# A change to a kernel

A Trainium2 kernel in raw Bass. Each change is traced through the code before it is run; then its result is given, and at the end why.

## The inputs

From the reference program:

~~~python
kernel_name = 'mk_vit_tower_d1_tok_img256_r4_7facf1'
~~~

The reference program's inputs, by name, type and shape:

~~~text
x: float32 [64, 64, 64, 3]
L0_tok_fc0_w: float32 [3, 32]
L0_tok_fc0_b: float32 [32]
L0_tok_sw0: float32 [32, 32, 20, 20]
L0_tok_cw0: float32 [32, 32]
L0_tok_cb0: float32 [32]
L0_tok_sw1: float32 [32, 32, 20, 20]
L0_tok_cw1: float32 [32, 32]
L0_tok_cb1: float32 [32]
L0_tok_sw2: float32 [32, 32, 20, 20]
L0_tok_cw2: float32 [32, 32]
L0_tok_cb2: float32 [32]
L0_tok_sw3: float32 [32, 32, 20, 20]
L0_tok_cw3: float32 [32, 32]
L0_tok_cb3: float32 [32]
L0_tok_fc1_w: float32 [32, 64]
L0_tok_fc1_b: float32 [64]
L0_tok_fc2_w: float32 [64, 1]
L0_tok_fc2_b: float32 [1]
L0_attn_Wq: float32 [64, 64]
L0_attn_bq: float32 [64]
L0_attn_Wk: float32 [64, 64]
L0_attn_bk: float32 [64]
L0_attn_Wv: float32 [64, 64]
L0_attn_bv: float32 [64]
L0_attn_Wo: float32 [64, 64]
L0_attn_bo: float32 [64]
L0_ffn_gate_w: float32 [64, 16]
L0_ffn_gate_b: float32 [16]
L0_ffn_w1: float32 [16, 64, 128]
L0_ffn_b1: float32 [16, 128]
L0_ffn_w2: float32 [16, 128, 64]
L0_ffn_b2: float32 [16, 64]
L0_ffn_gamma: float32 [64]
L0_ffn_beta: float32 [64]
~~~

## The kernel

This version passes the check below. Parts that the changes do not touch are left out, as marked.

~~~python
import numpy as np
import concourse.bass as bass
from concourse import mybir
from contextlib import ExitStack
# ... lines 5 to 10 stand in the diff
SPEC = KHH * MODES * 2
MIXN = 10
MIXS = KHH * MODES // MIXN
MF = MIXN * 2 * GI
F1F = 64
TOK, D, E, F = IMAGES * H, 64, 16, 128
# ... lines 17 to 25 left out
def dft_constants():
    k, w, h = np.arange(MODES), np.arange(W), np.arange(H)
    ang_w = 2 * np.pi * np.outer(w, k) / W
    ang_h = 2 * np.pi * np.outer(h, k) / H
    cw, sw, chh, shh = np.cos(ang_w), np.sin(ang_w), np.cos(ang_h), np.sin(ang_h)
    fh = np.zeros((2, H, 2, 2, KHP))
    ih = np.zeros((2, 2, KHP, 2, H))
    for a in range(2):
        fh[a, :, a, 0, :MODES], fh[a, :, a, 1, :MODES] = chh, -shh
        ih[a, 0, :MODES, a, :], ih[a, 1, :MODES, a, :] = chh.T, -shh.T
    fw = np.zeros((2, 2, WL, MODES, 2))
    iw = np.zeros((2 * MODES, 2, 2, WL))
    twice = np.where(k == 0, 1.0, 2.0)[:, None]
    for a in range(2):
        c, s = cw[a * WL:(a + 1) * WL], sw[a * WL:(a + 1) * WL]
        fw[a, 0, :, :, 0], fw[a, 1, :, :, 0] = c, s
        fw[a, 0, :, :, 1], fw[a, 1, :, :, 1] = -s, c
        iw[0::2, a, 0], iw[1::2, a, 0] = twice * c.T, -twice * s.T
        iw[0::2, a, 1], iw[1::2, a, 1] = twice * s.T, twice * c.T
    iw3 = np.concatenate([iw.reshape(40, 128)] * 3 + [np.zeros((8, 128))])
# ... lines 46 to 52 stand in the diff
    with ExitStack() as ctx:
        def sb(name, shape, dt=f32):
            return ctx.enter_context(nc.sbuf_tensor(name, shape, dt))
        def sem(name):
            return ctx.enter_context(nc.semaphore(name))
        stored_b = sb("stored_b", [128, GI, 1024])
        spec = sb("spec", [128, KHH * MODES, 2, GI])
        mix_slot = [sb(f"mix_slot{u}", [128, MIXN, 128]) for u in range(2)]
        stage_b = [sb(f"stage_b{u}", [128, 8, 128]) for u in range(2)]
        stage_t = sb("stage_t", [128, KHH, 3, 40], f32r)
        pix = sb("pix", [128, 8, C, 4])
        y_sb = sb("y_sb", [128, KHP, C])
        u_sb = sb("u_sb", [128, 8, C, 4])
        tt_sb = sb("tt_sb", [120, MODES, C], f32r)
        inv_w3 = sb("inv_w3", [120, 128], f32r)
        consts = sb("consts", [128, 554])
        fwd_h, inv_h, inv_w = consts[:, 0:128], consts[:, 128:256], consts[0:120, 256:384]
        in_low, in_high = consts[0:120, 552:553], consts[0:120, 553:554]
        ident, fwd_w = consts[:, 384:512], consts[:, 512:552]
# ... lines 72 to 80 stand in the diff
        fc2b_sb = sb("fc2b_sb", [8, 1])
# ... lines 82 to 104 stand in the diff
        block = ctx.enter_context(nc.Block())
        def image_loop(eng, body):
            body(0, None, 0, True, False)
            with eng.Fori(0, (GI - 2) // 2) as p:
# ... lines 109 to 136 stand in the diff
                with sp.Fori(0, steps // 2 - 1) as p:
                    for u in range(2):
                        load_mix(p * 2 + 2 + u, u, g * steps + p * 2 + 1 + u)
                with sp.Fori(0, GI // 2) as p:
                    for u in range(2):
                        m = g * GI + p * 2 + u
                        after(sp, dve_h, m + 1)
                        sp.dma_start(h_dram[ds(m, 1)].rearrange("m (r c) h -> (m r) (c h)", r=8),
                                     h_row[:, u, :]).then_inc(st_h[u], 16)
            for u in range(2):
# ... lines 147 to 157 stand in the diff
                        gp.sem_inc(passed, 1)
                        gp.tensor_copy(stage_b[u][:, :, :].rearrange("p a b -> p (a b)"),
                                       stored_b[:, ds(i, 1), :].rearrange("p a b -> p (a b)")).then_inc(pool_b, 1)
                    stage(0, 0, None)
                    stage(1, 1, None)
                    with gp.Fori(0, GI // 2 - 1) as p:
                        for u in range(2):
                            stage(p * 2 + 2 + u, u, xbase + p * 2 + u + 1)
        @block.tensor
# ... lines 167 to 174 stand in the diff
                for b in range(8):
                    src = pix[:, b, :, :].rearrange("p c w -> p (c w)")
                    last = pe.transpose(t_ps[:, b // 4, (b % 4) * 128:(b % 4 + 1) * 128], src, ident)
                last.then_inc(pe_bt, 1)
            def forward_h(f):
                after(pe, dve_s, f)
                for a in range(2):
                    last = mm(y_ps[:, a, :], fwd_h, a_flat[:, a, :], start=True, stop=True)
                last.then_inc(pe_y, 1)
            def forward_w(f):
                after(pe, dve_y, f + 1)
                y = y_sb[:, :, :].rearrange("p k c -> p (k c)")
                for k in range(KHH):
                    last = mm(s_ps[:, k * 40:(k + 1) * 40], y[:, k * 128:(k + 1) * 128], fwd_w, start=True, stop=True)
                last.then_inc(pe_s, 1)
            def transpose_spec(v, n_before):
                after(pe, dve_t, v + 1)
                after(pe, act_b, n_before)
                pe.sem_inc(passed, 1)
                for k in range(KHH):
                    last = pe.transpose(t_ps[0:120, k // 4, (k % 4) * 128:(k % 4 + 1) * 128],
                                        stage_t[:, k, :, :].rearrange("p a b -> p (a b)").bitcast(f32), ident)
                last.then_inc(pe_tt, 1)
            def inverse_w(v):
                after(pe, dve_tt, v + 1)
                after(pe, dve_u, v)
                t = tt_sb[:, :, :].rearrange("p k o -> p (k o)")
                mm(u_ps[:, 0, :], inv_w3[:, :], t[:, 0:512], start=True, stop=True)
                mm(u_ps[:, 1, 0:128], inv_w3[:, :], t[:, 512:640], start=True, stop=True).then_inc(pe_u, 1)
            def conv_inverse_h(layer, u, v):
                after(pe, pool_b, v + 1)
                after(pe, dve_u, v + 1)
                wc = conv_sb[:, ds(layer, 1), :].rearrange("p a b -> p (a b)")
                uf = u_sb[:, :, :, :].rearrange("p (a b) o w -> p a (b o w)", a=2)
                for a in range(2):
                    mm(x_ps[:, a, :], inv_h, uf[:, a, :], start=True, stop=False, skip_group_check=True)
# ... lines 211 to 229 stand in the diff
                        done = gl * (MIXS // 2) + p
                        pe.wait_ge(ld_mix[u], done * 16 + 16)
                        after(pe, (dve_mix, act_mix)[u], done)
                        for m in range(MIXN):
                            src = spec[:, ds((p * 2 + u) * MIXN + m, 1), :, :].rearrange("p a r i -> p (a r i)")
                            for k in range(2):
                                o = dst[k][0:64].rearrange("p a b -> p (a b)")[:, m * 2 * GI:(m + 1) * 2 * GI]
                                last = mm(o, mix_slot[u][:, m, k * 64:(k + 1) * 64], src, start=True, stop=True)
                        last.then_inc(pe_mix, 1)
                done = (gl + 1) * (MIXS // 2)
# ... lines 240 to 282 stand in the diff
                        after(pe, act_g, m * 4 + c - 1)
                    mm(y_ps[:, c % 2, :], fc1_sb[:, c % 2, :], b_last[:, (c // 2) * 512:(c // 2 + 1) * 512],
                       start=True, stop=True).then_inc(pe_fc1, 1)
                def fc2(m, c):
                    after(pe, act_g, m * 4 + c + 1)
                    mm(h_ps, fc2_sb[:, c, :], g_sb[:, c % 2, :], start=c == 0, stop=c == 3).then_inc(pe_fc2, 1)
                def head(m, n, pixels, between):
                    after(pe, act_b, n + 1)
                    fc1(m, 0)
                    fc1(m, 1)
                    between()
                    after(pe, act_pix, pixels)
                    fc2(m, 0)
                    fc1(m, 2)
                    fc2(m, 1)
                    fc1(m, 3)
# ... lines 299 to 318 stand in the diff
            pix_f = pix[:, :, :, :].rearrange("p a c w -> p (a c w)")
            x_f = x_ps.rearrange("p a b -> p (a b)")
            t_f = t_ps.rearrange("p a b -> p (a b)")
            def to_pixels(n, func):
                after(act, pe_x, n + 1)
                after(act, pe_bt, n)
                act.activation(pix_f, x_f, func).then_inc(act_pix, 1)
            def store_b(n, dst):
# ... lines 327 to 340 stand in the diff
                        after(act, pe_mix, gl * MIXS + p * 2 + 2)
                        for k, src in enumerate((t_ps, u_ps)):
                            dst = spec[k * 64:(k + 1) * 64, ds((p * 2 + 1) * MIXN, MIXN), :, :].rearrange("p m r i -> p (m r i)")
                            last = act.activation(dst, src[0:64].rearrange("p a b -> p (a b)")[:, 0:MF], ACT.Copy)
                        last.then_inc(act_mix, 1)
# ... lines 346 to 354 stand in the diff
                    for c in range(4):
                        after(act, pe_fc1, m * 4 + c + 1)
# ... lines 357 to 363 stand in the diff
                    store_b(n, b_last)
                image_loop(act, last_pass)
                head(g * GI + GI - 1)
# ... lines 367 to 376 stand in the diff
            dve.tensor_copy(rounded, inv_w).then_inc(inv_w_cut, 1)
            dve.wait_ge(inv_w_cut, 1)
            dve.tensor_tensor(rest, inv_w, rounded.bitcast(f32), ALU.subtract).then_inc(inv_w_cut, 1)
            dve.wait_ge(inv_w_cut, 2)
            dve.tensor_scalar(low, rest, in_low, None, ALU.mult).then_inc(inv_w_cut, 1)
            dve.wait_ge(inv_w_cut, 3)
            dve.scalar_tensor_tensor(inv_w3[:, :], rounded.bitcast(f32), in_high, low, ALU.mult, ALU.add).then_inc(inv_w_cut, 1)
            dve.wait_ge(inv_w_cut, 4)
            def stage_spec(v, i):
                after(dve, pe_tt, v)
                src = spec[:, :, :, ds(i, 1)].rearrange("p (a k) r c -> p a (k r c)", a=KHH)
                for part in (0, 2):
                    dve.tensor_copy(stage_t[:, :, part, :], src).then_inc(dve_high, 1)
                after(dve, dve_high, 2 * v + 2)
                dve.tensor_tensor(stage_t[:, :, 1, :], src, stage_t[:, :, 0, :].bitcast(f32), ALU.subtract).then_inc(dve_t, 1)
            def copy_tt(v):
                after(dve, pe_tt, v + 1)
                after(dve, pe_u, v)
                dve.tensor_copy(tt_sb[:, :, :].rearrange("p k o -> p (k o)"),
                                t_ps[0:120].rearrange("p a b -> p (a b)")[:, 0:640]).then_inc(dve_tt, 1)
            def turn_u(v, n):
                after(dve, pe_u, v + 1)
                after(dve, pe_x, n)
                src = u_ps.rearrange("p a (k o) -> p o (a k)", o=C)
                dve.transpose(u_sb[:, :, :, :].rearrange("p b o w -> p o b w"), src).then_inc(dve_u, 1)
            def turn_y(f):
                after(dve, pe_y, f + 1)
                after(dve, pe_s, f)
                src = y_ps.rearrange("p a (b c w) -> p c (a b) w", b=4, w=4)
                dve.transpose(y_sb[:, :, :].rearrange("p k c -> p c k"), src).then_inc(dve_y, 1)
            def keep_spec(f, i):
# ... lines 408 to 428 stand in the diff
                        after(dve, pe_mix, gl * MIXS + p * 2 + 1)
                        for k, src in enumerate((x_ps, y_ps)):
                            dst = spec[k * 64:(k + 1) * 64, ds((p * 2) * MIXN, MIXN), :, :].rearrange("p m r i -> p (m r i)")
                            last = dve.tensor_copy(dst, src[0:64].rearrange("p a b -> p (a b)")[:, 0:MF])
                        last.then_inc(dve_mix, 1)
                    after(dve, dve_mix, (gl + 1) * (MIXS // 2))
                    mode0 = spec[0:C, 0, 0, :]
                    dve.tensor_tensor(mode0, mode0, convb_sb[:, ds(layer, 1)].to_broadcast([C, GI]), ALU.add).then_inc(dve_cb, 1)
                    after(dve, dve_cb, gl + 2)
# ... lines 438 to 447 stand in the diff
                            copy_tt(v0 + i + 1)
# ... lines 449 to 463 stand in the diff
                    dve.tensor_scalar(h_row[:, u, :], h_ps, fc2b_sb[:, :], None, ALU.add).then_inc(dve_h, 1)
                def last_pass(i, prev, u, first, last):
# ... lines 466 to 472 stand in the diff
                keep_h(g * GI + GI - 1, (GI - 1) % 2)
def attention_and_experts(nc, h_dram, attn_w, moe_w1, moe_b1, moe_w2, moe_b2, gate_w, gate_b, selector, eye,
                          column_order, ln_gb, out):
    f32, f32r, u32 = mybir.dt.float32, mybir.dt.float32r, mybir.dt.uint32
    ALU, ACT, AX = mybir.AluOpType, mybir.ActivationFunctionType, mybir.AxisListType
    ds = bass.ds
    with ExitStack() as ctx:
        def sb(name, shape, dt=f32):
            return ctx.enter_context(nc.sbuf_tensor(name, shape, dt))
        def sem(name):
            return ctx.enter_context(nc.semaphore(name))
# ... lines 484 to 521 left out
        ident = sb("ident", [128, 128])
# ... lines 523 to 537 left out
        ld_attn, ld_moe, ld_tok = sem("ld_attn"), sem("ld_moe"), sem("ld_tok")
        st_out = sem("st_out")
        weights_cut, tail_init = sem("weights_cut"), sem("tail_init")
        t_pe, t_act, t_dve = sem("t_pe"), sem("t_act"), sem("t_dve")
        up_done, relu_done, gated_done = sem("up_done"), sem("relu_done"), sem("gated_done")
        high_done, low_done, down_done = sem("high_done"), sem("low_done"), sem("down_done")
        counted = [st_out]
        tail_passed = sem("tail_passed")
# ... lines 546 to 554 left out
        def _(sp):
            for s in counted:
                sp.sem_inc(s, 1)
            def load(c):
                sp.dma_start(h_in[:, :].rearrange("w (b h) -> w b h", h=H),
                             h_dram[ds(c * (CH // H), CH // H)].rearrange("b w h -> w b h")).then_inc(ld_tok, 16)
            out_rows = out.rearrange("b h w -> (b h) w").rearrange("(c t p) w -> c p t w", t=CT, p=128)
            load(0)
            for dst, src in ((ident[:, :], eye), (order[:, :], column_order), (attn_sb[:, :], attn_w),
                             (gb_sb[:, :, :], ln_gb.rearrange("(o a) d -> o a d", o=1).to_broadcast([128, 2, D]))):
                sp.dma_start(dst, src).then_inc(ld_attn, 16)
            for dst, src in moe_loads:
                sp.dma_start(whole(dst), src).then_inc(ld_moe, 16)
            def store(c):
                sp.wait_ge(t_dve, STEPS["dve"] * (c + 1))
                sp.dma_start(out_rows[ds(c, 1)].rearrange("c p t w -> p (c t) w"), tok_o[:, :, :]).then_inc(st_out, 16)
            with sp.Fori(0, TOK // CH - 1) as c:
                sp.wait_ge(t_pe, c * STEPS["pe"] + 1)
# ... lines 573 to 575 left out
            sp.wait_ge(st_out, 1 + 16 * (TOK // CH))
        @block.gpsimd
        def _(gp):
            gp.iota(iota_u[:, :], pattern=[[1, E]], base=0, channel_multiplier=0).then_inc(tail_init, 1)
            gp.wait_ge(ld_moe, 16 * NMOE)
            gp.tensor_copy(whole(sel), whole(sel_raw)).then_inc(weights_cut, 1)
            gp.tensor_copy(b2_hl[:, 0, :], b2_raw[:, :]).then_inc(weights_cut, 1)
            gp.tensor_copy(whole(w1_h), whole(w1_raw)).then_inc(weights_cut, 1)
            gp.tensor_copy(w2_hl[:, :, 0, :], w2_raw[:, :, :]).then_inc(weights_cut, 1)
            gp.wait_ge(weights_cut, 4)
            gp.tensor_tensor(b2_hl[:, 1, :], b2_raw[:, :], b2_hl[:, 0, :].bitcast(f32), ALU.subtract).then_inc(weights_cut, 1)
            gp.tensor_tensor(whole(w1_l), whole(w1_raw), whole(w1_h).bitcast(f32), ALU.subtract).then_inc(weights_cut, 1)
# ... lines 588 to 590 left out
        def _(pe):
            mm = pe.matmul
            pe.wait_ge(ld_attn, 16 * NATTN)
            pe.wait_ge(tail_init, 4)
            with pe.Fori(0, TOK // CH) as c:
# ... lines 596 to 601 left out
                pe.sem_inc(tail_passed, 1)
# ... lines 603 to 607 left out
                pe.sem_inc(tail_passed, 1)
# ... lines 609 to 623 left out
                pe.sem_inc(tail_passed, 1)
# ... lines 625 to 661 left out
                def up(k):
# ... lines 663 to 672 left out
                    mm(bank[:, GATE_BANK[k % 3], :], sel[:, e, :], gate_t[:, toks], start=True, stop=True).then_inc(up_done, 1)
                def down(k):
# ... lines 675 to 683 left out
                    mm(z, w2, gated_l[k % 3][:, :], start=False, stop=e == E - 1).then_inc(down_done, 1)
# ... lines 685 to 696 left out
        def _(act):
            act.wait_ge(ld_moe, 16 * NMOE)
            with act.Fori(0, TOK // CH) as c:
# ... lines 700 to 708 left out
                act.activation(whole(tok_h), bank[:, 4, :], ACT.Copy).then_inc(t_act, 1)
                root("var1")
                when(t_pe, 2, npe)
                act.activation(xt[0:D, :], two(0, D), ACT.Copy).then_inc(t_act, 1)
                when(t_pe, 3, npe)
                act.activation(q_t[:, :], two(2, D), ACT.Copy).then_inc(t_act, 1)
                when(t_pe, 5, npe)
                act.activation(v_sb[:, :, :].rearrange("p (b t) d -> p b (t d)", b=2), bank[:, 6:8, 0:4 * 66],
                               ACT.Copy).then_inc(t_act, 1)
                when(t_dve, PLACE["sub"], nd)
                act.activation(whole(score), whole(score), ACT.Exp, scale=float(D) ** -0.5).then_inc(t_act, 1)
                when(t_pe, 7, npe)
                act.activation(whole(prob_t), two(2, 128), ACT.Copy).then_inc(t_act, 1)
                root("var2")
                when(t_pe, 10, npe)
                act.activation(x_hl[:, :], two(0, 128), ACT.Copy).then_inc(t_act, 1)
# ... lines 725 to 727 left out
                act.activation(gate_t[:, :], two(4, 2 * E), ACT.Copy).then_inc(t_act, 1)
# ... lines 729 to 734 left out
                def high(k):
# ... lines 736 to 738 left out
                    act.activation(gated_h[k % 3][:, :], gated[k % 3][:, :], ACT.Copy).then_inc(high_done, 1)
# ... lines 740 to 746 left out
                act.activation(z_sb[:, :], two(4, 128), ACT.Copy).then_inc(t_act, 1)
                root("var3")
        @block.vector
        def _(dve):
# ... lines 751 to 757 left out
            with dve.Fori(0, TOK // CH) as c:
                nd, npe, na, steps = STEPS["dve"], STEPS["pe"], STEPS["act"], EXPERT_STEPS
                count = [0]
                def step(ins, name=None, alone=False, settle=True):
# ... lines 762 to 767 left out
                    if alone:
                        dve.sem_inc(tail_passed, 1)
# ... lines 770 to 840 left out
                def low(k):
# ... lines 842 to 861 left out
def kernel(**inputs):
    import numpy as _np
    import concourse.bacc as _bacc
    from concourse import mybir as _mybir
    from concourse.bass_utils import run_bass_kernel_spmd as _run
    a = {k: _np.asarray(v) for k, v in inputs.items()}
# ... lines 868 to 874 stand in the diff
        sw = a[f"{tok}sw{l}"].reshape(C, C, KHH, 4, MODES)
        for q in range(4):
            mix[l, :, :, q, :, q, :] = sw[:, :, :, q, :].transpose(2, 3, 0, 1)
            conv[:, q, l, :, q] = a[f"{tok}cw{l}"].T
    mix = mix.reshape(LAYERS * MIXS, MIXN, 128, 128).transpose(0, 2, 1, 3).reshape(LAYERS * MIXS, 128, MIXN * 128)
    convb = _np.stack([a[f"{tok}cb{l}"] for l in range(LAYERS)], 1)
    fc0 = _np.zeros((97, 8, C, 4), f)
# ... lines 882 to 887 stand in the diff
            fc1[:, 2 * j + q, j, q, :] = a[tok + "fc1_w"]
    fc1b = _np.concatenate([a[tok + "fc1_b"]] * 2).reshape(128, 1)
    fc2 = _np.zeros((2, F1F, 4, 4, 2), f)
    for q in range(2):
        for c in range(4):
            fc2[q, :, c, c, q] = a[tok + "fc2_w"][:, 0]
    def below(w, b):
        return _np.concatenate([w, b.reshape(1, -1)], 0)
    wq, bq, wk, bk = a[at + "Wq"], a[at + "bq"], a[at + "Wk"], a[at + "bk"]
    attn = _np.concatenate([below(wq.T, bq), below(wk.T, bk), below(a[at + "Wv"].T, a[at + "bv"]),
                            below(wq[0:1].T, bq[0:1]), below(wk[0:1].T, bk[0:1]),
                            below(a[at + "Wo"].T, a[at + "bo"])], 1)
    w1 = a[ff + "w1"].transpose(1, 0, 2).reshape(D, E * F)
# ... lines 901 to 908 stand in the diff
        "gate_b": a[ff + "gate_b"].reshape(1, E), "selector": sel, "eye": _np.eye(128, dtype=f),
        "column_order": _np.eye(D, dtype=f).reshape(2, 2, 4, 4, D).transpose(1, 3, 2, 0, 4).reshape(D, D),
        "ln_gb": _np.stack([a[ff + "gamma"], a[ff + "beta"]]),
    }
    nc = _bacc.Bacc("TRN2", target_bir_lowering=False, num_devices=1)
    feed, args = {}, []
    for name, v in arrays.items():
        v = _np.ascontiguousarray(v)
        feed[f"in_{name}"] = v
# ... lines 918 to 924 stand in the diff
~~~

## The check

Each version is built for the chip and then run in the instruction-level simulator with its race detector on. The run must end, and the outputs must be finite and agree with the reference within bounds. A version can fail by a data race, a semaphore race, a deadlock, NaN or inf, wrong values, a read of memory that it has not written, or a refusal by the build. The simulator fills memory that was never written with NaN and refuses most reads of bytes that still belong to an earlier tile.

## Change 1, to the kernel above

~~~diff
--- before.py
+++ after.py
@@ -5,6 +5,8 @@
 IMAGES, H, W, C, MODES, LAYERS = 64, 64, 64, 32, 20, 4
 GROUPS = 2
 GI = IMAGES // GROUPS
+Q = 4
+QUADS = GI // Q
 WL = W // 2
 KH4, KHH = 4, MODES // 4
 KHP = 32
@@ -46,7 +48,7 @@
     row = np.arange(128)[:, None]
     parts = [fh.reshape(128, 128), ih.reshape(128, 128), iw3, np.eye(128), fw.reshape(128, 40), row // 40 == 2, row // 40 < 2]
     return (np.concatenate(parts, 1) * np.array([0.125] * 384 + [1.0] * 128 + [0.125] * 40 + [1.0] * 2)).astype(np.float32)
-def token_tower(nc, x, dft, mix_w, conv_w, conv_b, fc0_w, fc1_w, fc1_b, fc2_w, fc2_b, h_dram):
+def token_tower(nc, x_rows, x_cols, dft, mix_w, conv_w, conv_b, fc0_w, fc0_spec, fc1_w, fc1_b, fc2_w, fc2_b, h_dram):
     f32, f32r = mybir.dt.float32, mybir.dt.float32r
     ALU, ACT, AX = mybir.AluOpType, mybir.ActivationFunctionType, mybir.AxisListType
     ds = bass.ds
@@ -72,9 +74,6 @@
         conv_sb = sb("conv_sb", [128, LAYERS, 128])
         convb_raw = sb("convb_raw", [C, LAYERS])
         convb_sb = sb("convb_sb", [C, LAYERS])
-        x_in = [sb(f"x_in{u}", [128, 96]) for u in range(2)]
-        xt_sb = sb("xt_sb", [97, 128])
-        fc0_sb = sb("fc0_sb", [97, 1024])
         fc1_sb = sb("fc1_sb", [128, 2, 128])
         fc1b_sb = sb("fc1b_sb", [128, 1])
         fc2_sb = sb("fc2_sb", [128, 4, 8])
@@ -82,23 +81,35 @@
         h_row = sb("h_row", [8, 2, 512])
         b_last = y_sb[:, :, :].rearrange("p a b -> p (a b)")
         g_sb = sb("g_sb", [128, 2, 512])
+        stage_f = [s[:, :, :].rearrange("p a b -> p (a b)") for s in stage_b]
+        x_a = [s[:, 0:Q * 96] for s in stage_f]
+        x_b = [s[0:97, 512:1024] for s in stage_f]
+        fc0_sb = pix[0:97, :, :, :].rearrange("p a b c -> p (a b c)")
+        lift_sb = u_sb[0:97, :, :, :].rearrange("p a b c -> p (a b c)")
+        y_f = y_sb[:, :, :].rearrange("p a b -> p (a b)")
+        yx_sb = y_f[:, 0:KHP * 3 * Q]
+        sx_sb = y_f[0:97, 512:512 + 3 * 40]
         ps = ctx.enter_context(nc.psum_tensor("ps", [128, 8, 512], f32))
         x_ps, y_ps, u_ps, t_ps = ps[:, 0:2], ps[:, 2:4], ps[:, 4:6], ps[:, 6:8]
         s_ps = ps[:, 2, 0:SPEC]
+        yx_ps, sx_ps = ps[:, 2, 0:Q * 96], ps[:, 3, 0:3 * 40]
         h_ps = ps[0:8, 0, :]
         ld_const = sem("ld_const")
         init_done, inv_w_cut = sem("init_done"), sem("inv_w_cut")
         ld_x = [sem(f"ld_x{u}") for u in range(2)]
         ld_mix = [sem(f"ld_mix{u}") for u in range(2)]
-        pe_xt, pe_x, pe_bt, pe_y, pe_s = sem("pe_xt"), sem("pe_x"), sem("pe_bt"), sem("pe_y"), sem("pe_s")
+        pe_x, pe_bt, pe_y, pe_s = sem("pe_x"), sem("pe_bt"), sem("pe_y"), sem("pe_s")
         pe_tt, pe_u, pe_mix, pe_fc1, pe_fc2 = sem("pe_tt"), sem("pe_u"), sem("pe_mix"), sem("pe_fc1"), sem("pe_fc2")
         act_pix, act_b, act_mix, act_g = sem("act_pix"), sem("act_b"), sem("act_mix"), sem("act_g")
-        dve_xt, dve_tt, dve_u, dve_y = sem("dve_xt"), sem("dve_tt"), sem("dve_u"), sem("dve_y")
+        dve_tt, dve_u, dve_y = sem("dve_tt"), sem("dve_u"), sem("dve_y")
         dve_s, dve_mix, dve_cb, dve_h = sem("dve_s"), sem("dve_mix"), sem("dve_cb"), sem("dve_h")
+        ld_lift = sem("ld_lift")
+        pe_yx, pe_sx, pe_lift, pe_b0 = sem("pe_yx"), sem("pe_sx"), sem("pe_lift"), sem("pe_b0")
+        dve_yx, dve_sx, dve_lift, dve_bias, act_b0 = sem("dve_yx"), sem("dve_sx"), sem("dve_lift"), sem("dve_bias"), sem("act_b0")
         pool_b, dve_high, dve_t = sem("pool_b"), sem("dve_high"), sem("dve_t")
         st_h = [sem(f"st_h{u}") for u in range(2)]
-        counted = [pe_xt, pe_x, pe_bt, pe_y, pe_s, pe_tt, pe_u, pe_mix, pe_fc1, pe_fc2, act_pix, act_b, act_mix, act_g,
-                   dve_xt, dve_tt, dve_u, dve_y, dve_s, dve_mix, dve_cb, dve_h, pool_b, dve_high, dve_t, *st_h]
+        counted = [pe_yx, pe_sx, pe_lift, pe_b0, dve_yx, dve_sx, dve_lift, act_b0, pe_x, pe_bt, pe_y, pe_s, pe_tt, pe_u, pe_mix, pe_fc1, pe_fc2, act_pix, act_b, act_mix, act_g,
+                   dve_tt, dve_u, dve_y, dve_s, dve_mix, dve_cb, dve_h, pool_b, dve_high, dve_t, *st_h]
         passed = sem("passed")
         def after(eng, s, n):
             eng.wait_ge(s, n + 1)
@@ -109,28 +120,34 @@
                 for k in range(2):
                     body(p * 2 + (1 + k), p * 2 + k, (1 + k) % 2, False, False)
             body(GI - 1, GI - 2, (GI - 1) % 2, False, True)
-        NCONST = 9
+        NCONST = 7
         @block.sync
         def _(sp):
             for s in counted:
                 sp.sem_inc(s, 1)
-            for dst, src in ((consts[:, :], dft), (fc0_sb[:, :], fc0_w), (conv_sb[:, :, :], conv_w),
+            for dst, src in ((consts[:, :], dft), (conv_sb[:, :, :], conv_w),
                              (convb_raw[:, :], conv_b), (fc1_sb[:, :, :], fc1_w), (fc1b_sb[:, :], fc1_b),
                              (fc2_sb[:, :, :], fc2_w), (fc2b_sb[:, :], fc2_b.to_broadcast([8, 1]))):
                 sp.dma_start(dst, src).then_inc(ld_const, 16)
-            def load_x(g, i, u, free):
-                after(sp, pe_xt, free)
-                sp.dma_start(x_in[u][:, :], x[ds(g * GI + i, 1)].rearrange("b p f -> p (b f)")).then_inc(ld_x[u], 16)
+            def load_x(q, u, free):
+                after(sp, pe_lift, free)
+                sp.dma_start(x_a[u], x_rows[ds(q, 1)].rearrange("q p f -> p (q f)")).then_inc(ld_x[u], 16)
+                sp.dma_start(x_b[u], x_cols[ds(q, 1)].rearrange("q p f -> p (q f)")).then_inc(ld_x[u], 16)
             def load_mix(s, u, free):
                 after(sp, pe_mix, free)
                 sp.dma_start(mix_slot[u][:, :, :].rearrange("p m o -> p (m o)"),
                              mix_w[ds(s, 1)].rearrange("s p f -> p (s f)")).then_inc(ld_mix[u], 16)
             with sp.Fori(0, GROUPS) as g:
-                load_x(g, 0, 0, g * GI)
-                load_x(g, 1, 1, g * GI)
-                with sp.Fori(0, GI // 2 - 1) as p:
+                after(sp, pe_x, g * LAYERS * GI)
+                after(sp, pe_bt, g * LAYERS * GI)
+                q0 = g * QUADS
+                load_x(q0, 0, q0)
+                sp.dma_start(fc0_sb, fc0_w).then_inc(ld_lift, 16)
+                sp.dma_start(lift_sb, fc0_spec).then_inc(ld_lift, 16)
+                load_x(q0 + 1, 1, q0)
+                with sp.Fori(0, QUADS // 2 - 1) as p:
                     for u in range(2):
-                        load_x(g, p * 2 + 2 + u, u, g * GI + p * 2 + u + 1)
+                        load_x(q0 + p * 2 + 2 + u, u, q0 + p * 2 + u + 1)
                 steps = LAYERS * MIXS
                 load_mix(0, 0, g * (steps - 1))
                 load_mix(1, 1, g * steps)
@@ -147,11 +164,11 @@
                 after(sp, st_h[u], 16 * IMAGES // 2)
         @block.gpsimd
         def _(gp):
-            gp.memset(xt_sb[:, :], 1.0).then_inc(init_done, 1)
             with gp.Fori(0, GROUPS) as g:
                 with gp.Fori(0, LAYERS) as layer:
-                    xbase = (g * (LAYERS + 1) + layer + 1) * GI
+                    xbase = (g * LAYERS + layer) * GI
                     after(gp, act_b, xbase)
+                    after(gp, act_b0, (g + 1) * QUADS * 8)
                     def stage(i, u, reads):
                         if reads is not None:
                             after(gp, pe_x, reads)
@@ -167,8 +184,8 @@
         def _(pe):
             mm = pe.matmul
             a_flat = pix[:, :, :, :].rearrange("p (a b) c w -> p a (b c w)", a=2)
-            pe.wait_ge(ld_const, 16 * (NCONST - 1))
-            pe.wait_ge(init_done, 2)
+            pe.wait_ge(ld_const, 16 * NCONST)
+            pe.wait_ge(init_done, 1)
             pe.wait_ge(inv_w_cut, 4)
             def transpose_pixels(n):
                 after(pe, act_pix, n + 1)
@@ -211,19 +228,12 @@
                     for b in range(4):
                         last = mm(x_ps[:, a, b * 128:(b + 1) * 128], stage_b[u][:, a * 4 + b, :], wc, start=False, stop=(b == 3), skip_group_check=True)
                 last.then_inc(pe_x, 1)
-            def transpose_x(m, u, lds, n_before):
-                pe.wait_ge(ld_x[u], lds)
-                after(pe, act_b, n_before)
-                pe.transpose(t_ps[0:96, 0, 0:128], x_in[u][:, :], ident).then_inc(pe_xt, 1)
-            def lift(m):
-                after(pe, dve_xt, m + 1)
-                for a in range(2):
-                    last = mm(x_ps[:, a, :], xt_sb[:, :], fc0_sb[:, a * 512:(a + 1) * 512], start=True, stop=True)
-                last.then_inc(pe_x, 1)
             def mix(g, layer):
                 gl = g * LAYERS + layer
-                after(pe, dve_s, gl * GI + GI)
-                after(pe, act_b, (g * (LAYERS + 1) + layer + 1) * GI)
+                after(pe, dve_s, (g * (LAYERS - 1) + layer) * GI)
+                after(pe, dve_lift, (g + 1) * QUADS)
+                after(pe, act_b, (g * LAYERS + layer) * GI)
+                after(pe, act_b0, (g + 1) * QUADS * 8)
                 pe.sem_inc(passed, 1)
                 with pe.Fori(0, MIXS // 2) as p:
                     for u, dst in ((0, (x_ps, y_ps)), (1, (t_ps, u_ps))):
@@ -240,43 +250,62 @@
                 after(pe, dve_mix, done)
                 after(pe, act_mix, done)
             with pe.Fori(0, GROUPS) as g:
-                nb = g * (LAYERS + 1) * GI
-                transpose_x(g * GI, 0, g * (16 * GI // 2) + 16, nb)
-                def first_pass(i, prev, u, first, last):
-                    m, n, f = g * GI + i, nb + i, g * LAYERS * GI + i
-                    after(pe, act_pix, n)
-                    lift(m)
-                    if not last:
-                        transpose_x(m + 1, 1 - u, g * (16 * GI // 2) + (i + u) * 8 + 16, n)
-                    if not first:
-                        forward_w(f - 1)
-                    if not last:
-                        after(pe, dve_xt, m + 2)
-                    transpose_pixels(n)
-                    forward_h(f)
-                image_loop(pe, first_pass)
-                forward_w(g * LAYERS * GI + GI - 1)
+                after(pe, act_b, g * LAYERS * GI)
+                pe.wait_ge(ld_lift, g * 32 + 32)
+                pe.sem_inc(passed, 1)
+                def quad(q, loads, u):
+                    pe.wait_ge(ld_x[u], loads)
+                    pe.sem_inc(passed, 1)
+                    mm(yx_ps, fwd_h, x_a[u], start=True, stop=True).then_inc(pe_yx, 1)
+                    def fc0(b):
+                        after(pe, act_b0, q * 8 + max(b - 1, 0))
+                        pe.sem_inc(passed, 1)
+                        mm(x_ps[:, b % 2, :], fc0_sb[:, b * 128:(b + 1) * 128], x_b[u], start=True, stop=True).then_inc(pe_b0, 1)
+                    for b in range(4):
+                        fc0(b)
+                    after(pe, dve_yx, q + 1)
+                    after(pe, dve_sx, q)
+                    pe.sem_inc(passed, 1)
+                    for k, kh in enumerate((8, 8, 4)):
+                        last = mm(sx_ps[0:kh * 3 * Q, k * 40:(k + 1) * 40], yx_sb[:, k * 96:k * 96 + kh * 3 * Q], fwd_w,
+                                  start=True, stop=True, skip_group_check=True)
+                    last.then_inc(pe_sx, 1)
+                    for b in range(4, 8):
+                        fc0(b)
+                    after(pe, dve_sx, q + 1)
+                    after(pe, dve_lift, q)
+                    pe.sem_inc(passed, 1)
+                    for i in range(Q):
+                        for k in range(KHH):
+                            rows = (97, 96, 48)[k // 2]
+                            o = (i % 2) * SPEC + k * 40
+                            last = mm(t_ps[:, i // 2, o:o + 40], lift_sb[0:rows, ((k % 2) * Q + i) * 128:((k % 2) * Q + i + 1) * 128],
+                                      sx_sb[0:rows, (k // 2) * 40:(k // 2 + 1) * 40], start=True, stop=True, skip_group_check=True)
+                    last.then_inc(pe_lift, 1)
+                with pe.Fori(0, QUADS // 2) as p:
+                    for u in range(2):
+                        quad(g * QUADS + p * 2 + u, (g * (QUADS // 2) + p) * 32 + 32, u)
                 with pe.Fori(0, LAYERS - 1) as layer:
                     mix(g, layer)
-                    v0, n0, f0 = (g * LAYERS + layer) * GI, nb + (layer + 1) * GI, (g * LAYERS + layer + 1) * GI
-                    transpose_spec(v0, n0)
+                    v0, f0 = (g * LAYERS + layer) * GI, (g * (LAYERS - 1) + layer) * GI
+                    transpose_spec(v0, v0)
                     inverse_w(v0)
                     def layer_pass(i, prev, u, first, last):
-                        v, n, f = v0 + i, n0 + i, f0 + i
+                        v, f = v0 + i, f0 + i
                         conv_inverse_h(layer, u, v)
                         if not last:
-                            transpose_spec(v + 1, n)
+                            transpose_spec(v + 1, v)
                         if not first:
                             forward_w(f - 1)
                         if not last:
                             inverse_w(v + 1)
-                        transpose_pixels(n)
+                        transpose_pixels(v)
                         forward_h(f)
                     image_loop(pe, layer_pass)
                     forward_w(f0 + GI - 1)
                 mix(g, LAYERS - 1)
-                v0, n0 = (g * LAYERS + LAYERS - 1) * GI, nb + LAYERS * GI
-                transpose_spec(v0, n0)
+                v0 = (g * LAYERS + LAYERS - 1) * GI
+                transpose_spec(v0, v0)
                 inverse_w(v0)
                 def fc1(m, c):
                     if c >= 2:
@@ -299,20 +328,20 @@
                     fc2(m, 2)
                     fc2(m, 3)
                 def last_pass(i, prev, u, first, last):
-                    v, n = v0 + i, n0 + i
+                    v = v0 + i
                     after(pe, dve_h, g * GI + (0 if prev is None else prev))
                     conv_inverse_h(LAYERS - 1, u, v)
                     if not last:
-                        transpose_spec(v + 1, n)
+                        transpose_spec(v + 1, v)
                     next_w = (lambda: None) if last else (lambda: inverse_w(v + 1))
                     if first:
                         next_w()
                     else:
-                        head(g * GI + prev, n0 + prev, n + 1, next_w)
-                    transpose_pixels(n)
+                        head(g * GI + prev, v0 + prev, v + 1, next_w)
+                    transpose_pixels(v)
                 image_loop(pe, last_pass)
                 after(pe, dve_h, g * GI + GI - 1)
-                head(g * GI + GI - 1, n0 + GI - 1, n0 + GI, lambda: None)
+                head(g * GI + GI - 1, v0 + GI - 1, v0 + GI, lambda: None)
                 after(pe, dve_h, g * GI + GI)
         @block.scalar
         def _(act):
@@ -327,14 +356,13 @@
                 after(act, pe_bt, n + 1)
                 act.activation(dst, t_f, ACT.Copy).then_inc(act_b, 1)
             with act.Fori(0, GROUPS) as g:
-                nb = g * (LAYERS + 1) * GI
                 def stored(i):
                     return stored_b[:, ds(i, 1), :].rearrange("p a b -> p (a b)")
-                def first_pass(i, prev, u, first, last):
-                    after(act, pe_y, g * LAYERS * GI + i)
-                    to_pixels(nb + i, ACT.Copy)
-                    store_b(nb + i, stored(i))
-                image_loop(act, first_pass)
+                with act.Fori(0, QUADS) as q:
+                    for b in range(8):
+                        after(act, pe_b0, (g * QUADS + q) * 8 + b + 1)
+                        act.activation(stored_b[:, ds(q * Q, Q), b * 128:(b + 1) * 128],
+                                       x_ps[:, b % 2, :].rearrange("p (i f) -> p i f", i=Q), ACT.Copy).then_inc(act_b0, 1)
                 def mix_evac(layer):
                     with act.Fori(0, MIXS // 2) as p:
                         gl = g * LAYERS + layer
@@ -346,9 +374,9 @@
                 with act.Fori(0, LAYERS - 1) as layer:
                     mix_evac(layer)
                     def layer_pass(i, prev, u, first, last):
-                        after(act, pe_y, (g * LAYERS + layer + 1) * GI + i)
-                        to_pixels(nb + (layer + 1) * GI + i, ACT.Gelu)
-                        store_b(nb + (layer + 1) * GI + i, stored(i))
+                        after(act, pe_y, (g * (LAYERS - 1) + layer) * GI + i)
+                        to_pixels((g * LAYERS + layer) * GI + i, ACT.Gelu)
+                        store_b((g * LAYERS + layer) * GI + i, stored(i))
                     image_loop(act, layer_pass)
                 mix_evac(LAYERS - 1)
                 def head(m):
@@ -357,7 +385,7 @@
                         after(act, pe_fc2, m * 4 + c - 1 if c >= 2 else m * 4)
                         act.activation(g_sb[:, c % 2, :], y_ps[:, c % 2, :], ACT.Gelu, bias=fc1b_sb[:, :]).then_inc(act_g, 1)
                 def last_pass(i, prev, u, first, last):
-                    n, m = nb + LAYERS * GI + i, g * GI + i
+                    n = (g * LAYERS + LAYERS - 1) * GI + i
                     to_pixels(n, ACT.Gelu)
                     if not first:
                         head(g * GI + prev)
@@ -367,10 +395,10 @@
         @block.vector
         def _(dve):
             dve.memset(u_ps, 0.0).then_inc(init_done, 1)
-            dve.wait_ge(ld_const, 16 * (NCONST - 1))
+            dve.wait_ge(ld_const, 16 * NCONST)
             dve.tensor_scalar(convb_sb[:, :], convb_raw[:, :], float(H * W) ** 0.5, None, ALU.mult).then_inc(dve_cb, 1)
             after(dve, dve_cb, 1)
-            dve.wait_ge(init_done, 2)
+            dve.wait_ge(init_done, 1)
             rounded = y_sb[0:120, :, :].rearrange("p a b -> p (a b)")[:, 0:128].bitcast(f32r)
             rest, low = u_sb[0:120, 0, 0:32, :], u_sb[0:120, 1, 0:32, :]
             rest, low = rest.rearrange("p a b -> p (a b)"), low.rearrange("p a b -> p (a b)")
@@ -408,21 +436,27 @@
                 after(dve, pe_s, f + 1)
                 dve.tensor_copy(spec[:, :, :, ds(i, 1)].rearrange("p a b c -> p (a b c)"), s_ps).then_inc(dve_s, 1)
             with dve.Fori(0, GROUPS) as g:
-                nb = g * (LAYERS + 1) * GI
-                def copy_xt(m, n):
-                    after(dve, pe_xt, m + 1)
-                    after(dve, pe_x, n)
-                    dve.tensor_copy(xt_sb[0:96, :], t_ps[0:96, 0, 0:128]).then_inc(dve_xt, 1)
-                copy_xt(g * GI, nb)
-                def first_pass(i, prev, u, first, last):
-                    m, f = g * GI + i, g * LAYERS * GI + i
-                    if not last:
-                        copy_xt(m + 1, nb + i + 1)
-                    if not first:
-                        keep_spec(f - 1, i - 1)
-                    turn_y(f)
-                image_loop(dve, first_pass)
-                keep_spec(g * LAYERS * GI + GI - 1, GI - 1)
+                dve.memset(sx_sb[96:97, :], 0.0).then_inc(dve_bias, 1)
+                dve.wait_ge(dve_bias, g * 2 + 1)
+                dve.memset(sx_sb[96:97, 0:1], float(H * W) ** 0.5).then_inc(dve_bias, 1)
+                dve.wait_ge(dve_bias, g * 2 + 2)
+                dve.sem_inc(passed, 1)
+                with dve.Fori(0, QUADS) as p:
+                    q = g * QUADS + p
+                    after(dve, pe_yx, q + 1)
+                    after(dve, pe_sx, q)
+                    dve.transpose(yx_sb.rearrange("p (k m) -> p m k", k=KHP),
+                                  yx_ps.rearrange("p (m w) -> p m w", w=WL)).then_inc(dve_yx, 1)
+                    after(dve, pe_sx, q + 1)
+                    after(dve, pe_lift, q)
+                    dve.tensor_copy(sx_sb[0:96, 0:80], sx_ps[0:96, 0:80])
+                    dve.tensor_copy(sx_sb[0:48, 80:120], sx_ps[0:48, 80:120]).then_inc(dve_sx, 1)
+                    after(dve, pe_lift, q + 1)
+                    for j in range(2):
+                        last = dve.tensor_copy(
+                            spec[:, :, :, ds(p * Q + j * 2, 2)].rearrange("p a b i -> p (a b) i"),
+                            t_ps[:, j, 0:2 * SPEC].rearrange("p (i m) -> p m i", i=2))
+                    last.then_inc(dve_lift, 1)
                 def mix_evac(layer):
                     gl = g * LAYERS + layer
                     with dve.Fori(0, MIXS // 2) as p:
@@ -438,10 +472,10 @@
                     after(dve, act_mix, (gl + 1) * (MIXS // 2))
                 with dve.Fori(0, LAYERS - 1) as layer:
                     mix_evac(layer)
-                    v0, n0, f0 = (g * LAYERS + layer) * GI, nb + (layer + 1) * GI, (g * LAYERS + layer + 1) * GI
+                    v0, f0 = (g * LAYERS + layer) * GI, (g * (LAYERS - 1) + layer) * GI
                     stage_spec(v0, 0)
                     copy_tt(v0)
-                    turn_u(v0, n0)
+                    turn_u(v0, v0)
                     def layer_pass(i, prev, u, first, last):
                         if not last:
                             stage_spec(v0 + i + 1, i + 1)
@@ -449,15 +483,15 @@
                         if not first:
                             keep_spec(f0 + i - 1, i - 1)
                         if not last:
-                            turn_u(v0 + i + 1, n0 + i + 1)
+                            turn_u(v0 + i + 1, v0 + i + 1)
                         turn_y(f0 + i)
                     image_loop(dve, layer_pass)
                     keep_spec(f0 + GI - 1, GI - 1)
                 mix_evac(LAYERS - 1)
-                v0, n0 = (g * LAYERS + LAYERS - 1) * GI, nb + LAYERS * GI
+                v0 = (g * LAYERS + LAYERS - 1) * GI
                 stage_spec(v0, 0)
                 copy_tt(v0)
-                turn_u(v0, n0)
+                turn_u(v0, v0)
                 def keep_h(m, u):
                     after(dve, pe_fc2, (m + 1) * 4)
                     after(dve, st_h[u], (m - u) * 8)
@@ -466,7 +500,7 @@
                     if not last:
                         stage_spec(v0 + i + 1, i + 1)
                         copy_tt(v0 + i + 1)
-                        turn_u(v0 + i + 1, n0 + i + 1)
+                        turn_u(v0 + i + 1, v0 + i + 1)
                     if not first:
                         keep_h(g * GI + prev, 1 - u)
                 image_loop(dve, last_pass)
@@ -868,7 +902,10 @@
     f = _np.float32
     tok, at, ff = "L0_tok_", "L0_attn_", "L0_ffn_"
     w4 = _np.arange(4)
-    x = a["x"].reshape(IMAGES, H, 2, WL * 3).transpose(0, 2, 1, 3).reshape(IMAGES, 128, WL * 3)
+    xq = a["x"].reshape(IMAGES // Q, Q, H, 2, WL, 3)
+    x_rows = xq.transpose(0, 3, 2, 1, 5, 4).reshape(IMAGES // Q, 128, Q * 96)
+    x_cols = _np.ones((IMAGES // Q, 97, Q * 128), f)
+    x_cols[:, 0:96] = xq.transpose(0, 4, 5, 1, 3, 2).reshape(IMAGES // Q, 96, Q * 128)
     mix = _np.zeros((LAYERS, KHH, MODES, 4, C, 4, C), f)
     conv = _np.zeros((C, 4, LAYERS, C, 4), f)
     for l in range(LAYERS):
@@ -882,6 +919,12 @@
     for w in range(WL):
         fc0[3 * w:3 * w + 3, w // 4, :, w % 4] = a[tok + "fc0_w"]
     fc0[96] = a[tok + "fc0_b"][None, :, None]
+    fc0s = _np.zeros((97, 2, Q, 4, C), f)
+    for kh in range(8):
+        for i in range(Q):
+            r = (kh * Q + i) * 3
+            fc0s[r:r + 3, kh // 4, i, kh % 4] = a[tok + "fc0_w"]
+    fc0s[96, 0, :, 0] = a[tok + "fc0_b"]
     fc1 = _np.zeros((C, 4, 2, 2, F1F), f)
     for j in range(2):
         for q in range(2):
@@ -901,8 +944,8 @@
     w2 = a[ff + "w2"].transpose(1, 0, 2).reshape(F, E * D)
     sel = _np.tile(_np.eye(E, dtype=f), (2, 1))[:, :, None].repeat(128, 2).reshape(2 * E, E * 128)
     arrays = {
-        "x": x, "dft": dft_constants(), "mix_w": mix, "conv_w": conv.reshape(128, LAYERS, 128), "conv_b": convb,
-        "fc0_w": fc0.reshape(97, 1024), "fc1_w": fc1.reshape(128, 2, 128), "fc1_b": fc1b, "fc2_w": fc2.reshape(128, 4, 8),
+        "x_rows": x_rows, "x_cols": x_cols, "dft": dft_constants(), "mix_w": mix, "conv_w": conv.reshape(128, LAYERS, 128), "conv_b": convb,
+        "fc0_w": fc0.reshape(97, 1024), "fc0_spec": fc0s.reshape(97, 1024), "fc1_w": fc1.reshape(128, 2, 128), "fc1_b": fc1b, "fc2_w": fc2.reshape(128, 4, 8),
         "fc2_b": a[tok + "fc2_b"].reshape(1, 1), "attn_w": attn,
         "moe_w1": _np.concatenate([w1, w1]), "moe_b1": a[ff + "b1"].T, "moe_w2": w2,
         "moe_b2": _np.concatenate([a[ff + "b2"]] * 2), "gate_w": _np.concatenate([a[ff + "gate_w"]] * 2),
@@ -918,7 +961,7 @@
         args.append(nc.dram_tensor(f"in_{name}", v.shape, _mybir.dt.from_np(v.dtype), kind="ExternalInput").ap())
     out = nc.dram_tensor("out_h", (IMAGES, H, W), _mybir.dt.float32, kind="ExternalOutput").ap()
     h_dram = nc.dram_tensor("h_tokens", (IMAGES, H, W), _mybir.dt.float32, kind="Internal").ap()
-    token_tower(nc, *args[:10], h_dram)
-    attention_and_experts(nc, h_dram, *args[10:], out)
+    token_tower(nc, *args[:12], h_dram)
+    attention_and_experts(nc, h_dram, *args[12:], out)
     r = _run(nc, [feed], core_ids=[0])
     return r.results[0]["out_h"]
~~~

### Trace

1. Hunks in diff order.
- Constants: adds `Q = 4` and `QUADS = 8` (GI is 32).
- Signature: twelve inputs now, with `x_rows`, `x_cols` and `fc0_spec` new.
- Buffers: drops `x_in`, `xt_sb` and the old `fc0_sb`. New views: `x_a`, `x_b` on `stage_b`; `fc0_sb` on `pix`; `lift_sb` on `u_sb`; `yx_sb`, `sx_sb` on `y_sb`; `yx_ps`, `sx_ps` on banks 2 and 3.
- Semaphores: drops `pe_xt`, `dve_xt`; adds `ld_lift`, `pe_yx`, `pe_sx`, `pe_lift`, `pe_b0`, `dve_yx`, `dve_sx`, `dve_lift`, `dve_bias`, `act_b0`.
- Sync: `NCONST = 7`, quad loads, and the two lift weights loaded per group.
- Pool: no memset; `xbase` rebased; new wait on `act_b0`.
- PE: `quad` replaces the first pass; pass counters are rebased.
- ACT: eight evacuations per quad into `stored_b`.
- DVE: start waits changed; bias row, quad loop; rebased indices.
- Host: new layouts and `args[:12]`.

2. Constants count. The tuple now has dft, conv_w, conv_b, fc1_w, fc1_b, fc2_w, fc2_b: seven DMAs. PE and DVE wait for `16 * NCONST` = 112, which equals 7 × 16. `init_done` has one producer left, the DVE memset of `u_ps`, and the waits ask for 1. The count closes.

3. Rebased counters. `pe_x`, `act_pix`, `pe_bt` and `act_b` now rise once per convolution pass, 4 × 32 per group, and use `v`. For g = 1, layer 0, `v0` = 128; `turn_u(128, 128)` waits for 128 finished `pe_x`, all from group 0. `pe_y`, `pe_s` and `dve_s` rise 3 × 32 per group, and `f0 = (g*3+layer)*GI`; `mix` at g = 1, layer 0 waits `dve_s` 96, exactly what group 0 gave. The Pool wait with `xbase` 0, then `p*2+u+1`, matches one `pe_x` per image. No deadlock shows here.

4. Quad loads. `load_x(q, u, free)` increments `ld_x[u]` by 32. For g = 0: quads 0, 2, 4, 6 in slot 0 need 32, 64, 96, 128; PE waits `(g*4+p)*32+32`, the same numbers. Quad 2 is loaded after `pe_lift` 1, the end of quad 0, so slot 0 is free. In the last trip quad 7 waits for `pe_lift` 6, the end of quad 5, the slot's earlier user. For g = 1 the loads follow `pe_x` 128 and `pe_bt` 128, so the Pool-written `stage_b` was consumed. The trailing Pool wait `after(gp, act_b0, (g+1)*QUADS*8)` covers the x reads, since the last `pe_b0` comes after all of them on PE, whose matmuls complete in program order.

5. Quad on PSUM. `yx_ps` is 384 fp32 in bank 2; the next quad's write follows this quad's wait on `dve_yx` q+1. `sx_ps` in bank 3 is rewritten after `dve_sx` q. `x_ps` bank b%2 is rewritten after `act_b0` q*8+b-1, which frees the evacuation two back. `t_ps` holds 2 × 200 columns per bank, below 512, and is rewritten after `dve_lift` q. Each matmul stays in its bank with at most 512 columns.

6. Quad values. The DVE transpose writes 32 × 12 elements, `yx_sb` of width 384. `kh` blocks of 96, 96 and 48 rows are copied to `sx_sb` and read with rows 97, 96, 48. Is row 96 written before the read? The two memsets on `sx_sb[96:97]`, with waits on `dve_bias` g*2+1 and g*2+2, precede the `dve_sx` signal. The value 64 equals 4096 × 0.125 × 0.125. Only block k//2 = 0 uses it; `fc0s[96, 0, :, 0]` puts the bias in kh 0 and block 1 has zeros. The layout of `x_cols` (image, half, row) matches `stored_b`'s `(i f)` split. Values agree on this path.

7. The aliases at group 1. `sx_sb` lies on `b_last`; DVE reaches its memset after the last `keep_h`, which waits for the last `pe_fc2`, hence after every fc1 read. `fc0_sb` on `pix` is loaded after `pe_bt` 128, the last read of `pix`. `lift_sb` on `u_sb` is loaded after `pe_x` 128, the last read of `u_sb`. Group 1 closes.

8. The aliases at group 0: who else uses `u_sb` early? At start DVE has `rest, low = u_sb[0:120, 0, 0:32, :], u_sb[0:120, 1, 0:32, :]`. It writes `rest` with the `subtract`, reads it for `low`, writes `low`, and reads `low` in the `scalar_tensor_tensor` into `inv_w3`. These are elements 0 to 255 of partitions 0 to 119.

The DMA `sp.dma_start(lift_sb, fc0_spec)` writes elements 0 to 1023 of partitions 0 to 96 of the same tensor. Overlap: 97 partitions × 1 KiB.

9. Does a wait order the two? Sync's waits before it are `after(sp, pe_x, 0)`, `after(sp, pe_bt, 0)` and the `pe_lift` wait with free 0, each `wait_ge(..., 1)`, met by Sync's own `sem_inc` at the top. No wait on `inv_w_cut` stands in the Sync block. In the other direction DVE waits for `ld_const` 112 and `init_done` 1, then its own `inv_w_cut`; none is `ld_lift`.

Could queue order after the constants help? The Trainium skill's DMA page says DMAs are not ordered by sharing a queue or engine; only a completion semaphore orders them. Here nothing at all ties this DMA to DVE's instructions.

PE waits both `inv_w_cut` 4 and `ld_lift` 32 before `quad`, which orders both with the matmul but not with each other. If the DMA lands first, DVE overwrites the lift weights; if it lands amid the cut, `inv_w3` takes wrong low parts.

10. Are the other early aliases safe? `rounded` on `y_sb` is touched only by DVE until its wait on `inv_w_cut` 4, and PE waits for the same; `yx_sb` and `sx_sb` are written by DVE later. `pix` and `stage_b` have no start-up user. So `u_sb` alone is exposed.

11. Earlier failures? The new operands look legal: memset starts at partition 96, matmul K is 97, 96 or 48 from partition 0, and no Pool or DMA operand is in PSUM. No starvation appeared. Ranking: the unordered write of `u_sb` in group 0 exists on every schedule, since no semaphore path exists either way; wrong values would be its consequence. The forecast is a data race between the `fc0_spec` load and the start-up split of `inv_w`.

Verdict before the run: it fails with a data race (chance of passing: 6 in 100).

### Result

The version failed with a data race.

~~~text
RaceCondition: Single-core race (core 0)
WRITE(u_sb) without proper synchronization with prior op WRITE(u_sb) that updates ld_lift to 32, but this WRITE only waited on ld_lift >= 0. The prior op is SDMA packets on HWDGE queue of SP (qSPDynamicHW) engines 0 (#10 on engine 0).
Prior Instruction I-121 :  SP DMACopy out=[dt.float32@u_sb_set:[[1024, 97], [1, 1024]]] in=[dt.float32@in_fc0_spec_set:[[1024, 97], [1, 1024]]] queue=qSPDynamicHW mode=Copy oob_is_err=True cce_op=AluOpType.bypass single_packet=False ant_dge_precooked=True  update:S[ld_lift]+=16
Current Instruction I-2024 : DVE TensorTensor wait:S[inv_w_cut]>=1 out=[dt.float32@u_sb_set:[[1024, 120], [1, 128]]] in=[dt.float32@consts_set+256:[[554, 120], [1, 128]], dt.float32@y_sb_set:[[1024, 120], [1, 128]]] op=AluOpType.subtract  update:S[inv_w_cut]++1
~~~

## Trying a fix

Step 9 found this fault. I-121 is the `fc0_spec` load into `u_sb`, raising `ld_lift`; I-2024 is the DVE `subtract` into `rest`, after `inv_w_cut` 1. Sync must wait for `inv_w_cut` 4, when the last read of `low` is done, before that load.

~~~diff
--- before.py
+++ after.py
@@ -144,4 +144,5 @@
                 load_x(q0, 0, q0)
                 sp.dma_start(fc0_sb, fc0_w).then_inc(ld_lift, 16)
+                sp.wait_ge(inv_w_cut, 4)
                 sp.dma_start(lift_sb, fc0_spec).then_inc(ld_lift, 16)
                 load_x(q0 + 1, 1, q0)
~~~

The fourth `inv_w_cut` follows every start-up read and write of `u_sb`, so the load lands behind them. DVE needs only `ld_const` 112 and its own counts to get there, and Sync has issued all seven constant loads earlier, so no cycle arises. The count stays at 4, so group 1 passes the wait. What remains is a second fault in the quad pass that the race hid; its counts and aliases recount cleanly, so passing is likely. Chance of passing: 85 in 100.

The patched version passed the check.

The run confirms that the named pair was unordered and that no second fault stops the check in the simulator; the patched version was not run on a chip. The patch cures the fault. In group 0 it gives up the overlap of the split with the `fc0_spec` load and quad 1's loads. Scratch that no DMA writes would also do. "only `ld_const` 112 and its own counts": the `dve_cb` wait for 2 also needs Sync's seed.

## Why change 1 failed

The rule is in the Trainium skill's DMA page: DMA data counts as landed only after a wait for its full completion increment, and a DMA engine waits on no semaphore itself, so its issuing queue has to wait. Before the change no DMA wrote `u_sb`, so the scratch was safe. A chip can be harmed: scratch over lift weights, or weights amid the split; not run.

The trace in hindsight. Steps 8 and 9 decided it, by the shared elements and by the waits on both sides. Step 9 is incomplete and step 11 is wrong in one detail each, and the verdict rests on neither. Step 9 leaves out DVE's `dve_cb` wait, which this load does not raise. In step 11, the matmuls into `yx_ps` and `sx_ps` contract over all 128 partitions, not 97, 96 or 48; they are legal too. Recounted: 7 constants give 112; the overlap is 97 partitions of 256 fp32 elements, 1 KiB each; `turn_u(128, 128)` and `dve_s` 96 at group 1 hold. The pass of the patched version supports steps 2 to 7 in the simulator: counters, quad loads and the group 1 aliases met no failure there. It also supports step 10, since `rounded` stays on `y_sb` in that version and no race was reported.

To carry over. When a change turns an existing buffer into a DMA destination, list every earlier user of those bytes, start-up scratch included, and check the first loop trip, where waits on seeded counters may hold nothing back.
